# A change to a kernel

A Trainium2 kernel in raw Bass. Each change is traced through the code before it is run; then its result is given, and at the end why.

## The inputs

The reference program's inputs, by name, type and shape:

~~~text
x: float32 [8, 1024, 64]
adj: float32 [1024, 1024]
L0_gnn_H: float32 [1024, 64]
L0_gnn_W: float32 [64, 64]
L0_gnn_W_ind: float32 [64, 64]
L0_gnn_a_node: float32 [64]
L0_gnn_a_gn: float32 [64]
L0_gnn_a_ge: float32 [64]
L0_gnn_fcW: float32 [64, 128]
L0_gnn_fcb: float32 [128]
L0_gnn_av: float32 [128]
L1_gnn_node_embeddings: float32 [1024, 16]
L1_gnn_Wq: float32 [64, 64]
L1_gnn_bq: float32 [64]
L1_gnn_Wk: float32 [64, 64]
L1_gnn_bk: float32 [64]
L1_gnn_Wv: float32 [64, 64]
L2_gnn_embedding: float32 [1024, 16]
L2_gnn_weight: float32 [16, 3, 64, 64]
L2_gnn_bias: float32 [16, 64]
L3_gnn_net_params: float32 [8192]
~~~

## The kernel

This version passes the check below. Parts that the changes do not touch are left out, as marked.

~~~python
from contextlib import ExitStack
import concourse.bass as bass
from concourse import mybir
F32 = mybir.dt.float32
F32R = mybir.dt.float32r
BF16 = mybir.dt.bfloat16
I32 = mybir.dt.int32
ALU = mybir.AluOpType
ACT = mybir.ActivationFunctionType
AX = mybir.AxisListType
P = 128
B = 8
N = 1024
F = 64
E = 64
NT = N // P
BP = B // 2
BF = B * F
HALF = N // 2
D = 16
CHUNKS = 3
ROUND = CHUNKS * P
ROUNDS = -(-P * E // ROUND)
# ... lines 24 to 27 left out
C_ID = 0
C_ID2 = C_ID + P
C_ONE = C_ID2 + P
C_BEFORE = C_ONE + P
C_TRI = C_BEFORE + P
C_STEP = C_TRI + NT + 1
C_IOTA = C_STEP + ROUNDS + 1
C_PJ = C_IOTA + ROUND
C_M1 = C_PJ + CHUNKS * (ROUNDS + 1)
C_NEGH = C_M1 + 1
CW = C_NEGH + 2 * NT
# ... lines 39 to 44 left out
W_FCB = W_FC + 2 * P
# ... lines 46 to 55 left out
def program(nc, x_nat, x_tr, adj_tr, h_nat, h_tr, consts, weights, w01, w2, emb_bias, out):
    ctx = ExitStack()
    with ctx:
        def sb(name, shape, dt=F32):
            return ctx.enter_context(nc.sbuf_tensor(name, shape, dt))
        stage_sems = []
        def sem(name):
            stage_sems.append(nc.alloc_semaphore(name))
            return stage_sems[-1]
# ... lines 65 to 68 left out
        PS = ctx.enter_context(nc.psum_tensor("PS", [P, 8, 512], F32))
        ADJH = sb("ADJH", [P, NT, N], F32R)
        ADJL = sb("ADJL", [P, NT, N], F32R)
        CN = sb("CN", [P, CW])
        WT = sb("WT", [P, WW])
        SLOT = NT * BF
        SLOTS_IN_ARENA = 7
        arena_at = -(-nc.sbuf_base // 32) * 32
        arena = sb("arena", [P, SLOTS_IN_ARENA * SLOT])
        def rounded(name, column, shape):
            n = 1
            for k in shape[1:]:
                n *= k
            assert column + n <= SLOTS_IN_ARENA * SLOT
            return nc.alloc_sbuf_tensor_at(name, shape, F32R, offset=arena_at + 4 * column)
        def node_major(slot):
            return arena[:, slot * SLOT:(slot + 1) * SLOT].rearrange("p (t c) -> p t c", t=NT)
# ... lines 86 to 89 left out
        def bits(ap):
            return ap.bitcast(F32)
        def wt(at, n, rows=P):
# ... lines 93 to 95 left out
        def groups(ap):
            return ap.rearrange("p (b f) -> p b f", f=F)
        def spread(ap, n=F):
            return ap.unsqueeze(2).broadcast_to([ap.shape[0], ap.shape[1], n])
# ... lines 100 to 107 left out
        def link(dve, ins):
            ln_count[0] += 1
            ins.then_inc(ln_step, 1)
            dve.wait_ge(ln_step, ln_count[0])
# ... lines 112 to 115 left out
        def norm_scales(dve, n, at=0, sign=0.5):
# ... lines 117 to 139 left out
        def adjacent(pe, rest, t, acc, high, low, parts=None):
# ... lines 141 to 152 left out
        XN = node_major(5)
        XT = feature_major(0)
        HP = node_major(2)
# ... lines 156 to 170 left out
        LOT, HIT = (arena[:, 4 * SLOT + 3 * N + i * NT * (ROUNDS + 1):4 * SLOT + 3 * N + (i + 1) * NT * (ROUNDS + 1)]
# ... lines 172 to 182 left out
        first_i = sb("first_i", [1, NT + 1], I32)
# ... lines 184 to 188 left out
        HM = sb("HM", [P, NT, 17])
        edges_at, edge_cols = SLOT + SLOT // 2, BP * F
        AG, AGM, AEX, HE = (arena[:, edges_at + i * edge_cols:edges_at + (i + 1) * edge_cols].rearrange("p (q f) -> p q f", f=F)
# ... lines 192 to 195 left out
        SM = sb("SM", [P, 17])
        AGBD = sb("AGBD", [P, B, F])
        DG = arena[:, SLOT:SLOT + B * E].rearrange("p (b e) -> p b e", e=E)
# ... lines 199 to 204 stand in the diff
        consts_in, early_in, weights_in, x_in, hT_in, hN_in, one_ready = (
            sem(s) for s in ("consts_in", "early_in", "weights_in", "x_in", "hT_in", "hN_in", "one_ready"))
        xT_in = [sem(f"xT_in{q}") for q in range(BP)]
        adj_in = [sem(f"adj_in{i}") for i in range(4)]
# ... lines 209 to 214 left out
        hg_ready, hg_out = sem("hg_ready"), sem("hg_out")
        ind_ready, deg_ready, diag_ready, rdg_ready, ind_out = (
            sem(s) for s in ("ind_ready", "deg_ready", "diag_ready", "rdg_ready", "ind_out"))
        et_ready, et_outA, et_outD = sem("et_ready"), sem("et_outA"), sem("et_outD")
        rz_ready, agg_ready, agg_out, aex_done, he_ready = (
# ... lines 220 to 228 stand in the diff
        def turn_bank(q):
            return (0, 0, 4, 6)[q]
        def xw_bank(t):
# ... lines 232 to 234 left out
        with nc.Block() as block:
            @block.sync
            def _(sp):
                for q in range(BP):
                    sp.dma_start(XT[:, q, :], x_tr[q * P:(q + 1) * P, :]).then_inc(xT_in[q], 16)
                sp.dma_start(hN, h_nat.rearrange("(t p) e -> p t e", p=P)).then_inc(hN_in, 16)
                for t in range(NT):
# ... lines 242 to 247 stand in the diff
                pool.memset(AGBD[:, :, :], 0.0).then_inc(zero_set, 1)
                pool.memset(HM[:, :, :], 0.0).then_inc(zero_set, 1)
                pool.memset(zero16[:, :], 0.0).then_inc(zero_set, 1)
                pool.wait_ge(sl, 1)
                pool.memset(SM[0:64, 16:17], 1.0).then_inc(zero_set, 1)
                for t in range(NT):
# ... lines 254 to 259 stand in the diff
                act.dma_start(maskT, h_tr).then_inc(hT_in, 16)
                act.dma_start(CN[:, :], consts).then_inc(consts_in, 16)
                act.dma_start(WT[:, W_EARLY:WW], weights[:, W_EARLY:WW]).then_inc(weights_in, 16)
# ... lines 263 to 314 left out
                def industry_out(t):
                    act.wait_ge(rdg_ready, 1)
                    act.wait_ge(ind_ready, t + 1)
                    act.activation(IND[:, t, :], PS[:, ind_bank(t), :], ACT.Copy, bias=1.0,
                                   scale=rdg[:, t:t + 1]).then_inc(ind_out, 1)
# ... lines 320 to 340 left out
                for par in range(2):
                    act.activation(THE[:, par:BP:2, :], PS[:, 6 + par, 2 * P:4 * P].rearrange("p (a c) -> p a c", c=P), ACT.Tanh,
                                   bias=wt(W_FCB, 1)).then_inc(the_done, 1)
# ... lines 344 to 351 stand in the diff
                    dn[0] += 1
                    ins.then_inc(dstep, 1)
                    dve.wait_ge(dstep, dn[0])
# ... lines 355 to 361 left out
                def largest(q):
                    dve.wait_ge(lg_in, q + 1)
                    dve.tensor_reduce(nmx[:, q:q + 1], logit_banks(q).rearrange("p a n -> p (a n)"), AX.X, ALU.max,
                                      negate=True).then_inc(ex_max, 1)
# ... lines 366 to 393 left out
                dve.reciprocal(rZ[:, :], Zs[:, :]).then_inc(rz_ready, 1)
                rest_seen_in(0)
# ... lines 396 to 401 stand in the diff
                xw_low(1)
                dve.wait_ge(aex_done, 1)
                link(dve.tensor_scalar(AEX[:, :, :], AEX[:, :, :], 1.0, -1.0, ALU.min, ALU.add))
# ... lines 405 to 419 left out
                link(dve.tensor_tensor(AGM[:, :, :], AGM[:, :, :],
                                       wt(W_GE, F).unsqueeze(1).broadcast_to([P, BP, F]), ALU.mult))
                link(dve.tensor_reduce(ae[:, :], AGM[:, :, :], AX.X, ALU.add))
                dve.wait_ge(zero_set, 4)
# ... lines 424 to 430 stand in the diff
                link(dve.tensor_reduce(degH[:, :], hN, AX.X, ALU.add))
                link(dve.tensor_scalar(none[:, :], degH[:, :], 0.0, None, ALU.is_equal))
                dve.scalar_tensor_tensor(degE[:, :], none[:, :], float(E), degH[:, :], ALU.mult, ALU.add).then_inc(degT_ready, 1)
# ... lines 434 to 452 left out
                for par in range(2):
                    r = slice(64 * par, 64 * par + 64)
                    ins = dve.tensor_copy(SM[r, B + par:2 * B:2], PS[r, 5, 0:BP])
                link(ins)
                dve.tensor_tensor(DG[:, :, :], CN[:, C_ID2:C_ID2 + E].unsqueeze(1).broadcast_to([P, B, E]),
                                  spread(SM[:, B:2 * B], E), ALU.mult).then_inc(sm_ready, 1)
                link(dve.tensor_tensor(P1, P1, spread(degS[:, :], E), ALU.add))
                dve.tensor_tensor(P1, P1, eff.rearrange("p (t e) -> p t e", e=E), ALU.mult)
                for table, at in ((LOT, LO), (HIT, HI)):
                    dve.tensor_tensor(table.rearrange("p (t k) -> p t k", t=NT), spread(at[:, :], ROUNDS + 1),
# ... lines 463 to 473 stand in the diff
                    return pe.matmul(PS[:, 2 + t % 2, tile(q)], XT[:, q, tile(t)], wt(W_H, P), start=True, stop=True)
                def node_scores():
# ... lines 476 to 501 left out
                def logits(q):
                    if q == 0:
                        pe.wait_ge(mask_ready, 1)
                        pe.wait_ge(pick_ready, 2)
                        pe.wait_ge(low_out, 2)
                    if q >= 2:
                        pe.wait_ge(ex_done, q - 1)
                    for half in range(2):
                        s = slice(half * HALF, (half + 1) * HALF)
                        ins = pe.matmul(logit_banks(q)[:, half, :], PICK[:, tile(q)], TERMS[:, s], start=True, stop=True)
                    ins.then_inc(lg_in, 1)
# ... lines 513 to 577 left out
                def industry(t):
                    if t == 0:
                        pe.wait_ge(agg_out, 1)
                    if t == 2:
                        pe.wait_ge(diag_ready, 1)
                    if t >= 4:
                        pe.wait_ge(ind_out, t - 3)
                    adjacent(pe, rest, t, PS[:, ind_bank(t), :], lambda m: XWH[:, m, :],
                             lambda m: XWL[:, m, :]).then_inc(ind_ready, 1)
# ... lines 587 to 592 left out
                pe.wait_ge(kq_ready, 2)
                pe.matmul(PS[0:1, 5, 3 * P:3 * P + NT + 1], kq[:, :], CN[0:NT, C_TRI:C_TRI + NT + 1], start=True, stop=True).then_inc(kq_ready, 1)
                industry(1)
                pe.wait_ge(the_done, 2)
# ... lines 597 to 659 stand in the diff
                    ins.then_inc(r_ready, 1)
                def turn_nodes():
                    for c in range(CHUNKS):
                        ins = pe.transpose(PS[:, 6, tile(c)], NSF[:, c, :], ident)
# ... lines 664 to 668 left out
                def small_sums(t):
# ... lines 670 to 673 left out
                    ins.then_inc(small_ready, 1)
                def gather(t, c):
                    acc = PS[:, bank_of[c], :]
                    pe.matmul(acc, NSG[:, c, :], HPH[:, bass.ds(t, 1), :], start=True, stop=False, skip_group_check=True)
# ... lines 678 to 691 stand in the diff
                pe.wait_ge(selg_ready, 1)
                gather(0, B_)
                gather(0, A_)
# ... lines 695 to 698 left out
                for t in range(NT):
# ... lines 700 to 704 left out
                    with pe.Fori(first[t], first[t + 1]) as j:
                        k_next, t_next = next_round(j, t, first)
# ... lines 707 to 727 left out
                        scatter(C_)
                        for c in range(CHUNKS):
# ... lines 730 to 892 stand in the diff
        HRING = 3
        KP = sb("KP", [P, BP, NT, 2])
        th_diff, gT_r, iT_r, gT_o, iT_o, fc_ready, tn_done, av_done, kap_ready, gx_ready, kap_scaled, ig_scaled, ig_ready = (
            sem(s) for s in ("th_diff", "gT_r", "iT_r", "gT_o", "iT_o", "fc_ready", "tn_done", "av_done", "kap_ready",
# ... lines 897 to 902 left out
        with nc.Block() as block:
            @block.vector
            def _(dve):
# ... lines 906 to 911 left out
                for q in range(BP):
# ... lines 913 to 931 left out
                    centre, scale = x1_norm(dve, q, 1)
# ... lines 933 to 937 left out
            def _(pool):
                def apply_norm(q):
                    centre, scale = x1_norm(pool, q, 0)
                    norm_rstd(pool, 2 * NT, 2 * NT * q, q + 1)
                    centre().then_inc(x1_centredP, 1)
                    pool.wait_ge(x1_centredP, q + 1)
                    pool.wait_ge(ln_rstd, q + 1)
                    scale().then_inc(x1_doneP, 1)
                for q in range(BP):
                    pool.wait_ge(iT_r, q + 1)
                    pool.tensor_tensor(X1[:, :, tile(q)], IND[:, :, tile(q)], GN[:, :, tile(q)], ALU.subtract).then_inc(ig_ready, 1)
                    pool.wait_ge(gT_r, q + 1)
                    pool.wait_ge(ig_ready, q + 1)
                    pool.tensor_tensor(GN[:, :, tile(q)], GN[:, :, tile(q)], XN[:, :, tile(q)], ALU.add).then_inc(gx_ready, 1)
                    if q >= 2:
                        apply_norm(q - 2)
                apply_norm(BP - 2)
                apply_norm(BP - 1)
# ... lines 956 to 1032 left out
        NMX, ZZ, RZ = SMALLS
# ... lines 1034 to 1060 left out
        with nc.Block() as block:
            @block.sync
            def _(sp):
                sp.wait_ge(avn_ready, PAIRS)
                sp.dma_start(EB, emb_bias).then_inc(eb_in, 16)
                sp.dma_start(W2F, w2).then_inc(w_in, 16)
                sp.dma_start(W01F, w01).then_inc(w_in, 16)
# ... lines 1068 to 1111 left out
                            ins = pe.matmul(banks("S", 2 * i + par)[:, half, :], KT[q % 2][r, tile(m)], QT[q % 2][r, c],
                                            start=True, stop=True)
# ... lines 1114 to 1234 left out
            def _(dve):
# ... lines 1236 to 1255 left out
                for i in range(PAIRS + 1):
                    q, m = i // NT, i % NT
                    if i < PAIRS:
                        for par in range(2):
                            dve.wait_ge(s1_ready, 2 * i + par + 1)
                            dve.tensor_reduce(NMX[:, i, par:par + 1], banks("S", 2 * i + par), AX.XY, ALU.max,
                                              negate=True).then_inc(max_ready, 1)
# ... lines 1263 to 1280 left out
                centre, scale = norm_apply(dve, X1[:, 4:8, tile(BP - 1)], 2 * NT * (BP - 1) + 8, 4, 2)
                centre().then_inc(centredD, 1)
                dve.wait_ge(centredD, 1)
                dve.wait_ge(ln_rstd, 2 * BP)
                scale().then_inc(x2_doneD, 1)
# ... lines 1286 to 1292 stand in the diff
        AL = rounded("AL", SLOT, [P, NT, BF])
        GH = rounded("GH", 5 * SLOT, [P, BP, N])
        GL = rounded("GL", 6 * SLOT, [P, BP, N])
# ... lines 1296 to 1306 left out
        shift_ready, x3_done, n_h, n_l = (sem(s) for s in ("shift_ready", "x3_done", "n_h", "n_l"))
        xx_ready = sem("xx_ready")
        DH = 8
        DV = 5
# ... lines 1311 to 1318 stand in the diff
            rounds += [(t, j) for j in range(2)] + ([(t + 1, None)] if t + 1 < NT else []) + [(t, j) for j in range(2, UNITS)]
        def four_banks(t, j):
# ... lines 1321 to 1350 left out
        with nc.Block() as block:
            @block.sync
            def _(sp):
                def normalised(q):
                    if q == 0:
                        sp.wait_ge(x4_doneP, 1)
                        sp.wait_ge(x4_doneD, 1)
                    if q == 1:
                        sp.wait_ge(x4_doneP, 2)
                        sp.wait_ge(x4_doneA, NT)
                    if q == 2:
                        sp.wait_ge(x4_doneA, 3 * NT)
                    if q == 3:
                        sp.wait_ge(x4_doneP, 3)
                        sp.wait_ge(x4_doneD, 2)
                for b in range(B):
                    if b % 2 == 0:
                        normalised(b // 2)
                    sp.dma_start(out[b].rearrange("(t p) f -> p t f", p=P), X4[:, :, b * F:(b + 1) * F]).then_inc(stored, 16)
                sp.wait_ge(stored, 16 * B)
# ... lines 1371 to 1765 left out
        for at in (W_A16 + F * q, W_A16 + F * q + 32):
# ... lines 1767 to 1801 left out
~~~

## The check

Each version is built for the chip and then run in the instruction-level simulator with its race detector on. The run must end, and the outputs must be finite and agree with the reference within bounds. A version can fail by a data race, a semaphore race, a deadlock, NaN or inf, wrong values, a read of memory that it has not written, or a refusal by the build. The simulator fills memory that was never written with NaN and refuses most reads of bytes that still belong to an earlier tile.

## Change 1, to the kernel above

~~~diff
--- before.py
+++ after.py
@@ -199,6 +199,8 @@
         SEB = arena[:, SLOT + B * E:SLOT + 2 * B * E].rearrange("p (b e) -> p b e", e=E)
         LGM = arena[:, SLOT + 2 * B * E:SLOT + 4 * B * E].rearrange("p (a b e) -> p a b e", a=2, e=E)
         zero16 = sb("zero16", [P, 512], BF16)
+        spare_at = -(-nc.sbuf_base // 32) * 32
+        spare = sb("spare", [P, 2 * N + BF])
         ONR = rounded("ONR", 4 * SLOT + 2 * N, [P, P])
         rest_max = sb("rest_max", [P, NT + 1])
         has_rest = sb("has_rest", [1, 1], I32)
@@ -220,9 +222,53 @@
             sem(s) for s in ("rz_ready", "agg_ready", "agg_out", "aex_done", "he_ready"))
         heT_ready, heT_out, fce_ready, the_done, se_ready, sm_ready, seB_ready, seB_out = (
             sem(s) for s in ("heT_ready", "heT_out", "fce_ready", "the_done", "se_ready", "sm_ready", "seB_ready", "seB_out"))
-        zero_set, dstep, degT_ready, kq_ready, first_ready, sl = (
-            sem(s) for s in ("zero_set", "dstep", "degT_ready", "kq_ready", "first_ready", "sl"))
+        zero_set, dstep, degT_ready, kq_ready, first_ready, sl, agbd_ready, hm_ready = (
+            sem(s) for s in ("zero_set", "dstep", "degT_ready", "kq_ready", "first_ready", "sl", "agbd_ready", "hm_ready"))
         dn = [0]
+        GN = node_major(1)
+        HPH = rounded("HPH", 0, [P, NT, BF])
+        HPL = rounded("HPL", 2 * SLOT, [P, NT, BF])
+        S1 = arena[:, 6 * SLOT:6 * SLOT + CHUNKS * BF].rearrange("p (c k) -> p c k", k=BF)
+        AGS = nc.alloc_sbuf_tensor_at("AGS", [P, BF], F32R, offset=spare_at + 4 * (N))
+        AGM1 = nc.alloc_sbuf_tensor_at("AGM1", [P, BF], F32R, offset=spare_at + 4 * (N + BF))
+        SELF = nc.alloc_sbuf_tensor_at("SELF", [P, CHUNKS, P], F32R, offset=spare_at + 4 * (0))
+        SELG = nc.alloc_sbuf_tensor_at("SELG", [P, CHUNKS, P], F32R, offset=spare_at + 4 * (ROUND))
+        NSG = nc.alloc_sbuf_tensor_at("NSG", [P, CHUNKS, P], F32R, offset=spare_at + 4 * (2 * N))
+        S0 = arena[:, 4 * SLOT:4 * SLOT + CHUNKS * BF].rearrange("p (c k) -> p c k", k=BF)
+        NSF = arena[:, 4 * SLOT + CHUNKS * BF:4 * SLOT + CHUNKS * BF + ROUND].rearrange("p (c n) -> p c n", n=P)
+        EST = arena[:, 4 * SLOT + CHUNKS * BF + ROUND:4 * SLOT + CHUNKS * BF + 2 * ROUND].rearrange("p (c n) -> p c n", n=P)
+        NST = arena[:, 4 * SLOT + 3 * N + BF:4 * SLOT + 3 * N + BF + ROUND].rearrange("p (c n) -> p c n", n=P)
+        TS = sb("TS", [P, CHUNKS, 17])
+        LG = sb("LG", [P, CHUNKS, B])
+        TH = sb("TH", [P, CHUNKS, B])
+        XC = sb("XC", [P, CHUNKS, B])
+        BE = sb("BE", [P, CHUNKS, B])
+        CC = sb("CC", [P, CHUNKS, B])
+        ZS = sb("ZS", [P, NT, B])
+        iota = CN[:, C_IOTA:C_IOTA + ROUND].rearrange("p (c n) -> p c n", n=P)
+        SMALL_AT, ZN_AT = CHUNKS * E, 0
+        A_, B_, C_ = range(CHUNKS)
+        bank_of = (0, 1, 0)
+        fold_ready, agh_ready, agl_ready, agn_ready, hph_ready, hpl_ready = (
+            sem(s) for s in ("fold_ready", "agh_ready", "agl_ready", "agn_ready", "hph_ready", "hpl_ready"))
+        ns_half, ns_ready, r_ready, nt_ready, nst_out, est_ready, sT_ready, self_ready, nsg_ready, selg_ready, small_ready = (
+            sem(s) for s in ("ns_half", "ns_ready", "r_ready", "nt_ready", "nst_out", "est_ready", "sT_ready", "self_ready",
+                             "nsg_ready", "selg_ready", "small_ready"))
+        ts_ready, lg_ready, thh_ready, xc_ready, be_ready, cc_ready, gath_ready, m_ready, z_ready, e_ready, t_ready, w_ready = (
+            sem(s) for s in ("ts_ready", "lg_ready", "thh_ready", "xc_ready", "be_ready", "cc_ready", "gath_ready", "m_ready",
+                             "z_ready", "e_ready", "t_ready", "w_ready"))
+        acc_done, acc_out, rn_ready, g_done = (sem(s) for s in ("acc_done", "acc_out", "rn_ready", "g_done"))
+        def first_rounds(eng):
+            eng.wait_ge(first_ready, 1)
+            return [eng.value_load(first_i[0:1, t:t + 1], min_val=0, max_val=NT * ROUNDS) for t in range(NT + 1)]
+        def next_round(j, t, first):
+            k = nc.s_assert_within(j - first[t], 0, ROUNDS - 1, skip_runtime_bounds_check_because="a tile takes at most ROUNDS rounds")
+            if t + 1 == NT:
+                return k + 1, t
+            more = nc.s_assert_within(j + 1 < first[t + 1], 0, 1, skip_runtime_bounds_check_because="a comparison")
+            k_next = nc.s_assert_within((k + 1) * more, 0, ROUNDS, skip_runtime_bounds_check_because="k is at most ROUNDS - 1")
+            t_next = nc.s_assert_within(t + 1 - more, t, t + 1, skip_runtime_bounds_check_because="more is 0 or 1")
+            return k_next, t_next
         def logit_banks(q):
             return PS[:, 4 + 2 * (q % 2):6 + 2 * (q % 2), :]
         TURNS = (0, 2, 1, 3)
@@ -242,6 +288,10 @@
                     if t >= 4:
                         sp.wait_ge(adjl_ready, t - 3)
                     sp.dma_start(RAW[:, t % 4, :], adj_tr[t * P:(t + 1) * P, :]).then_inc(adj_in[t % 4], 16)
+                sp.wait_ge(ind_ready, NT)
+                sp.dma_start(XN.rearrange("p t (b f) -> p t b f", f=F),
+                             x_nat.rearrange("(t p) b f -> p t b f", p=P)).then_inc(x_in, 16)
+                sp.wait_ge(x_in, 16)
             @block.gpsimd
             def _(pool):
                 pool.memset(SM[:, :], 0.0).then_inc(sl, 1)
@@ -254,6 +304,29 @@
                     pool.wait_ge(adj_in[t % 4], 16 * (t // 4 + 1))
                     pool.wait_ge(adjh_ready, t + 1)
                     pool.tensor_tensor(ADJL[:, t, :], RAW[:, t % 4, :], bits(ADJH[:, t, :]), ALU.subtract).then_inc(adjl_ready, 1)
+                def low(t):
+                    pool.wait_ge(hph_ready, t + 1)
+                    pool.tensor_tensor(HPL[:, t, :], HP[:, t, :], bits(HPH[:, t, :]), ALU.subtract).then_inc(hpl_ready, 1)
+                low(0)
+                low(1)
+                first = first_rounds(pool)
+                for t in range(NT):
+                    with pool.Fori(first[t], first[t + 1]) as j:
+                        pool.wait_ge(xc_ready, j + 1)
+                        pool.wait_ge(acc_done, j + 1)
+                        pool.tensor_tensor(CC[:, :, :], XC[:, :, :], TS[:, :, 16:17].broadcast_to([P, CHUNKS, B]),
+                                           ALU.mult).then_inc(cc_ready, 1)
+                        pool.wait_ge(cc_ready, j + 1)
+                        for c in range(CHUNKS):
+                            pool.wait_ge(t_ready, CHUNKS * j + (c + 1))
+                            pool.tensor_tensor(groups(S1[:, c, :]), groups(S1[:, c, :]), spread(CC[:, c, :]),
+                                               ALU.mult).then_inc(w_ready, 1)
+                    if t + 2 < NT:
+                        low(t + 2)
+                    if t >= 1:
+                        pool.wait_ge(rn_ready, t)
+                        pool.tensor_tensor(groups(GN[:, t - 1, :]), groups(GN[:, t - 1, :]), spread(ZS[:, t - 1, :]),
+                                           ALU.mult).then_inc(g_done, 1)
             @block.scalar
             def _(act):
                 act.dma_start(WT[:, 0:W_EARLY], weights[:, 0:W_EARLY]).then_inc(early_in, 16)
@@ -344,8 +417,70 @@
                 industry_out(1)
                 act.wait_ge(seB_ready, 1)
                 act.activation(SEB[:, :, :], PS[:, 4, :].rearrange("p (b e) -> p b e", e=E), ACT.Copy).then_inc(seB_out, 1)
-                for t in range(2, NT):
-                    industry_out(t)
+                industry_out(2)
+                def high(t):
+                    act.activation(HPH[:, t, :], HP[:, t, :], ACT.Copy).then_inc(hph_ready, 1)
+                def edges_out(dst, done):
+                    act.activation(dst[:, :, :], PS[:, 6, 0:ROUND].rearrange("p (c n) -> p c n", n=P), ACT.Copy).then_inc(done, 1)
+                def nodes_copy():
+                    act.activation(NSG[:, :, :], NSF[:, :, :], ACT.Copy).then_inc(nsg_ready, 1)
+                def tanh():
+                    act.activation(TH[:, :, :], TS[:, :, 0:B], ACT.Tanh).then_inc(thh_ready, 1)
+                def sigmoid():
+                    act.activation(BE[:, :, :], TH[:, :, :], ACT.Copy, scale=0.5, bias=0.5).then_inc(be_ready, 1)
+                def likely():
+                    act.activation(XC[:, :, :], LG[:, :, :], ACT.Exp).then_inc(xc_ready, 1)
+                act.wait_ge(fold_ready, 1)
+                act.activation(AGS[:, :], PS[:, 7, :], ACT.Copy).then_inc(agh_ready, 1)
+                high(0)
+                first = first_rounds(act)
+                industry_out(3)
+                act.wait_ge(agl_ready, 1)
+                act.activation(AGM1[:, :], bits(AGS[:, :]), ACT.Copy, scale=-1.0).then_inc(agn_ready, 1)
+                high(1)
+                industry_out(4)
+                industry_out(5)
+                act.wait_ge(sT_ready, 1)
+                edges_out(SELF, self_ready)
+                nodes_copy()
+                edges_out(SELG, selg_ready)
+                industry_out(6)
+                act.wait_ge(ts_ready, 1)
+                tanh()
+                act.wait_ge(thh_ready, 1)
+                sigmoid()
+                act.wait_ge(lg_ready, 1)
+                likely()
+                industry_out(7)
+                for t in range(NT):
+                    with act.Fori(first[t], first[t + 1]) as j:
+                        def grow(c):
+                            act.wait_ge(z_ready, CHUNKS * j + (c + 1))
+                            act.activation(S1[:, c, :], S0[:, c, :], ACT.Exp, bias=CN[:, C_M1:C_M1 + 1]).then_inc(e_ready, 1)
+                        act.wait_ge(nt_ready, j + 1)
+                        act.wait_ge(acc_done, j + 1)
+                        act.activation(NST[:, :, :], PS[:, 6, 0:ROUND].rearrange("p (c n) -> p c n", n=P), ACT.Copy).then_inc(nst_out, 1)
+                        grow(A_)
+                        grow(B_)
+                        act.wait_ge(sT_ready, j + 2)
+                        act.wait_ge(small_ready, j + 1)
+                        edges_out(SELF, self_ready)
+                        act.wait_ge(gath_ready, CHUNKS * j + 3)
+                        nodes_copy()
+                        edges_out(SELG, selg_ready)
+                        grow(C_)
+                        act.wait_ge(ts_ready, j + 2)
+                        tanh()
+                        act.wait_ge(thh_ready, j + 2)
+                        sigmoid()
+                        act.wait_ge(lg_ready, j + 2)
+                        act.wait_ge(cc_ready, j + 1)
+                        likely()
+                    if t + 2 < NT:
+                        high(t + 2)
+                    act.wait_ge(acc_done, first[t + 1] + 1)
+                    act.activation(GN[:, t, :], PS[:, 4, :], ACT.Copy)
+                    act.activation(ZS[:, t, :], PS[:, 7, ZN_AT:ZN_AT + B], ACT.Copy).then_inc(acc_out, 1)
             @block.vector
             def _(dve):
                 def link(ins):
@@ -396,6 +531,20 @@
                 turned_copy(3)
                 for t in range(1, 5):
                     rest_seen_in(t)
+                def from_first(at):
+                    return dve.tensor_scalar(NSF[:, :, :], iota, LOT[:, bass.ds(at, 1)], None, ALU.is_ge)
+                def to_last(at):
+                    return dve.scalar_tensor_tensor(NSF[:, :, :], iota, HIT[:, bass.ds(at, 1)], NSF[:, :, :], ALU.is_lt, ALU.mult)
+                def edges(k):
+                    for c in range(CHUNKS):
+                        ins = dve.tensor_scalar(EST[:, c, :].rearrange("p (k e) -> p k e", k=2),
+                                                PS[:, 5, c * E:(c + 1) * E].unsqueeze(1).broadcast_to([P, 2, E]),
+                                                CN[:, bass.ds(C_PJ + CHUNKS * k + c, 1)], None, ALU.is_equal)
+                    ins.then_inc(est_ready, 1)
+                def small_out():
+                    dve.tensor_copy(TS[:, :, :], PS[:, 5, SMALL_AT:SMALL_AT + 17 * CHUNKS].rearrange("p (c k) -> p c k", k=17)).then_inc(ts_ready, 1)
+                def logits():
+                    dve.tensor_scalar(LG[:, :, :], TS[:, :, B:2 * B], 0.0, None, ALU.min).then_inc(lg_ready, 1)
                 dve.wait_ge(agg_out, 1)
                 link(dve.tensor_scalar(AGM[:, :, :], AG[:, :, :], -1.0, None, ALU.add))
                 xw_low(0)
@@ -424,7 +573,8 @@
                 for par in range(2):
                     r = slice(64 * par, 64 * par + 64)
                     dve.tensor_scalar(SM[r, par:B:2], ae[r, :], 0.5, None, ALU.mult)
-                    dve.tensor_copy(AGBD[r, par:B:2, :], AG[r, :, :])
+                    ins = dve.tensor_copy(AGBD[r, par:B:2, :], AG[r, :, :])
+                ins.then_inc(agbd_ready, 1)
                 dve.wait_ge(hN_in, 16)
                 link(dve.tensor_scalar(hN, hN, 0.0, None, ALU.is_gt))
                 dve.tensor_scalar(limN, hN, BIG, NEG, ALU.mult, ALU.add)
@@ -463,11 +613,70 @@
                                       CN[:, C_STEP:C_STEP + ROUNDS + 1].unsqueeze(1).broadcast_to([P, NT, ROUNDS + 1]), ALU.subtract)
                 dve.wait_ge(kq_ready, 3)
                 dve.tensor_copy(first_i[:, :], PS[0:1, 5, 3 * P:3 * P + NT + 1]).then_inc(first_ready, 1)
+                from_first(0).then_inc(ns_half, 1)
+                dve.wait_ge(ns_half, 1)
+                to_last(0).then_inc(ns_ready, 1)
+                first = first_rounds(dve)
                 dve.wait_ge(seB_out, 1)
                 for t in range(NT):
                     link(dve.tensor_tensor(LGM[:, t % 2, :, :], SEB[:, :, :],
                                            limN[:, t:t + 1, :].broadcast_to([P, B, E]), ALU.min))
-                    dve.tensor_reduce(HM[:, t, B:2 * B], LGM[:, t % 2, :, :], AX.X, ALU.max, negate=True)
+                    ins = dve.tensor_reduce(HM[:, t, B:2 * B], LGM[:, t % 2, :, :], AX.X, ALU.max, negate=True)
+                    if t == 2:
+                        dve.wait_ge(agh_ready, 1)
+                        dve.tensor_tensor(AGS[64:128, :], PS[64:128, 7, :], bits(AGS[64:128, :]), ALU.subtract).then_inc(agl_ready, 1)
+                    if t == 4:
+                        dve.wait_ge(r_ready, 1)
+                        edges(0)
+                ins.then_inc(hm_ready, 1)
+                dve.wait_ge(small_ready, 1)
+                small_out()
+                dve.wait_ge(ts_ready, 1)
+                logits()
+                for t in range(NT):
+                    with dve.Fori(first[t], first[t + 1]) as j:
+                        k_next, t_next = next_round(j, t, first)
+                        at = t_next * (ROUNDS + 1) + k_next
+                        def mix(c, nth):
+                            dve.wait_ge(gath_ready, CHUNKS * j + nth)
+                            dve.tensor_tensor(groups(S0[:, c, :]), groups(PS[:, bank_of[c], :]), spread(BE[:, c, :]),
+                                              ALU.mult).then_inc(m_ready, 1)
+                        def shift(c, nth):
+                            dve.wait_ge(m_ready, CHUNKS * j + nth)
+                            dve.tensor_tensor(S0[:, c, :], S0[:, c, :], PS[:, 2 + bank_of[c], :], ALU.add).then_inc(z_ready, 1)
+                        def bend(c):
+                            dve.wait_ge(e_ready, CHUNKS * j + (c + 1))
+                            dve.scalar_tensor_tensor(S1[:, c, :], S1[:, c, :], 1.0, S0[:, c, :], ALU.min, ALU.max).then_inc(t_ready, 1)
+                        dve.wait_ge(be_ready, j + 1)
+                        mix(B_, 1)
+                        mix(A_, 2)
+                        dve.wait_ge(selg_ready, j + 1)
+                        dve.wait_ge(nt_ready, j + 1)
+                        from_first(at).then_inc(ns_half, 1)
+                        shift(A_, 2)
+                        dve.wait_ge(ns_half, j + 2)
+                        to_last(at).then_inc(ns_ready, 1)
+                        shift(B_, 1)
+                        bend(A_)
+                        dve.wait_ge(r_ready, j + 2)
+                        dve.wait_ge(sT_ready, j + 1)
+                        edges(k_next)
+                        mix(C_, 3)
+                        bend(B_)
+                        shift(C_, 3)
+                        dve.wait_ge(small_ready, j + 2)
+                        dve.wait_ge(cc_ready, j + 1)
+                        small_out()
+                        bend(C_)
+                        dve.wait_ge(ts_ready, j + 2)
+                        logits()
+                    if t >= 1:
+                        dve.wait_ge(acc_out, t)
+                        dve.reciprocal(ZS[:, t - 1, :], ZS[:, t - 1, :]).then_inc(rn_ready, 1)
+                dve.wait_ge(acc_out, NT)
+                dve.reciprocal(ZS[:, NT - 1, :], ZS[:, NT - 1, :]).then_inc(rn_ready, 1)
+                dve.wait_ge(rn_ready, NT)
+                dve.tensor_tensor(groups(GN[:, NT - 1, :]), groups(GN[:, NT - 1, :]), spread(ZS[:, NT - 1, :]), ALU.mult)
             @block.tensor
             def _(pe):
                 def h_part(t, q):
@@ -597,63 +806,12 @@
                 for q in range(BP):
                     ins = pe.matmul(PS[:, 5, q:q + 1], THE[:, q, :], wt(W_AV, 1), start=True, stop=True)
                 ins.then_inc(se_ready, 1)
+                pe.wait_ge(agbd_ready, 1)
+                pe.matmul(PS[:, 7, :], CN[:, C_ID2:C_ID2 + P], AGBD[:, :, :].rearrange("p b f -> p (b f)"),
+                          start=True, stop=True).then_inc(fold_ready, 1)
                 industry(2)
                 pe.wait_ge(sm_ready, 1)
                 pe.matmul(PS[:, 4, :], ones, DG[:, :, :].rearrange("p b e -> p (b e)"), start=True, stop=True).then_inc(seB_ready, 1)
-                for t in range(3, NT):
-                    industry(t)
-        GN = node_major(1)
-        HPH = rounded("HPH", 0, [P, NT, BF])
-        HPL = rounded("HPL", 2 * SLOT, [P, NT, BF])
-        S1 = arena[:, 6 * SLOT:6 * SLOT + CHUNKS * BF].rearrange("p (c k) -> p c k", k=BF)
-        AGS = rounded("AGS", 6 * SLOT + CHUNKS * BF, [P, BF])
-        AGM1 = rounded("AGM1", 6 * SLOT + CHUNKS * BF + BF, [P, BF])
-        SELF = rounded("SELF", 6 * SLOT + CHUNKS * BF + 2 * BF, [P, CHUNKS, P])
-        SELG = rounded("SELG", 6 * SLOT + CHUNKS * BF + 2 * BF + ROUND, [P, CHUNKS, P])
-        NSG = rounded("NSG", 6 * SLOT + CHUNKS * BF + 2 * BF + 2 * ROUND, [P, CHUNKS, P])
-        S0 = arena[:, 4 * SLOT:4 * SLOT + CHUNKS * BF].rearrange("p (c k) -> p c k", k=BF)
-        NSF = arena[:, 4 * SLOT + CHUNKS * BF:4 * SLOT + CHUNKS * BF + ROUND].rearrange("p (c n) -> p c n", n=P)
-        EST = arena[:, 4 * SLOT + CHUNKS * BF + ROUND:4 * SLOT + CHUNKS * BF + 2 * ROUND].rearrange("p (c n) -> p c n", n=P)
-        NST = arena[:, 4 * SLOT + 3 * N + BF:4 * SLOT + 3 * N + BF + ROUND].rearrange("p (c n) -> p c n", n=P)
-        TS = sb("TS", [P, CHUNKS, 17])
-        LG = sb("LG", [P, CHUNKS, B])
-        TH = sb("TH", [P, CHUNKS, B])
-        XC = sb("XC", [P, CHUNKS, B])
-        BE = sb("BE", [P, CHUNKS, B])
-        CC = sb("CC", [P, CHUNKS, B])
-        ZS = sb("ZS", [P, NT, B])
-        iota = CN[:, C_IOTA:C_IOTA + ROUND].rearrange("p (c n) -> p c n", n=P)
-        SMALL_AT, ZN_AT = CHUNKS * E, 0
-        A_, B_, C_ = range(CHUNKS)
-        bank_of = (0, 1, 0)
-        fold_ready, agh_ready, agl_ready, agn_ready, hph_ready, hpl_ready = (
-            sem(s) for s in ("fold_ready", "agh_ready", "agl_ready", "agn_ready", "hph_ready", "hpl_ready"))
-        ns_half, ns_ready, r_ready, nt_ready, nst_out, est_ready, sT_ready, self_ready, nsg_ready, selg_ready, small_ready = (
-            sem(s) for s in ("ns_half", "ns_ready", "r_ready", "nt_ready", "nst_out", "est_ready", "sT_ready", "self_ready",
-                             "nsg_ready", "selg_ready", "small_ready"))
-        ts_ready, lg_ready, thh_ready, xc_ready, be_ready, cc_ready, gath_ready, m_ready, z_ready, e_ready, t_ready, w_ready = (
-            sem(s) for s in ("ts_ready", "lg_ready", "thh_ready", "xc_ready", "be_ready", "cc_ready", "gath_ready", "m_ready",
-                             "z_ready", "e_ready", "t_ready", "w_ready"))
-        acc_done, acc_out, rn_ready, g_done = (sem(s) for s in ("acc_done", "acc_out", "rn_ready", "g_done"))
-        def first_rounds(eng):
-            return [eng.value_load(first_i[0:1, t:t + 1], min_val=0, max_val=NT * ROUNDS) for t in range(NT + 1)]
-        def next_round(j, t, first):
-            k = nc.s_assert_within(j - first[t], 0, ROUNDS - 1, skip_runtime_bounds_check_because="a tile takes at most ROUNDS rounds")
-            if t + 1 == NT:
-                return k + 1, t
-            more = nc.s_assert_within(j + 1 < first[t + 1], 0, 1, skip_runtime_bounds_check_because="a comparison")
-            k_next = nc.s_assert_within((k + 1) * more, 0, ROUNDS, skip_runtime_bounds_check_because="k is at most ROUNDS - 1")
-            t_next = nc.s_assert_within(t + 1 - more, t, t + 1, skip_runtime_bounds_check_because="more is 0 or 1")
-            return k_next, t_next
-        with nc.Block() as block:
-            @block.sync
-            def _(sp):
-                sp.dma_start(XN.rearrange("p t (b f) -> p t b f", f=F),
-                             x_nat.rearrange("(t p) b f -> p t b f", p=P)).then_inc(x_in, 16)
-                sp.wait_ge(x_in, 16)
-            @block.tensor
-            def _(pe):
-                first = first_rounds(pe)
                 def edge_rows(t):
                     for c in range(CHUNKS):
                         ins = pe.matmul(PS[:, 5, c * E:(c + 1) * E], NSF[:, c, :], P1[:, bass.ds(t, 1), :], start=True, stop=True)
@@ -678,14 +836,21 @@
                     pe.matmul(acc, NSG[:, c, :], HPL[:, bass.ds(t, 1), :], start=False, stop=False, skip_group_check=True)
                     pe.matmul(acc, SELG[:, c, :], AGM1[:, :], start=False, stop=True, skip_group_check=True)
                     pe.matmul(PS[:, 2 + bank_of[c], :], SELG[:, c, :], AGS[:, :], start=True, stop=True).then_inc(gath_ready, 1)
-                pe.matmul(PS[:, 7, :], CN[:, C_ID2:C_ID2 + P], AGBD[:, :, :].rearrange("p b f -> p (b f)"),
-                          start=True, stop=True).then_inc(fold_ready, 1)
+                industry(3)
+                pe.wait_ge(seB_out, 1)
                 pe.wait_ge(ns_ready, 1)
                 edge_rows(0)
+                industry(4)
+                first = first_rounds(pe)
+                industry(5)
                 pe.wait_ge(est_ready, 1)
                 turn_edges()
+                industry(6)
                 pe.wait_ge(self_ready, 1)
+                pe.wait_ge(hm_ready, 1)
                 small_sums(0)
+                industry(7)
+                pe.wait_ge(ind_out, NT)
                 pe.wait_ge(agn_ready, 1)
                 pe.wait_ge(hpl_ready, 1)
                 pe.wait_ge(nsg_ready, 1)
@@ -730,163 +895,6 @@
                             ins = pe.matmul(PS[:, 7, ZN_AT:ZN_AT + B], NST[:, c, :], CC[:, c, :], start=False, stop=True,
                                             skip_group_check=True)
                         ins.then_inc(acc_done, 1)
-            @block.vector
-            def _(dve):
-                first = first_rounds(dve)
-                def from_first(at):
-                    return dve.tensor_scalar(NSF[:, :, :], iota, LOT[:, bass.ds(at, 1)], None, ALU.is_ge)
-                def to_last(at):
-                    return dve.scalar_tensor_tensor(NSF[:, :, :], iota, HIT[:, bass.ds(at, 1)], NSF[:, :, :], ALU.is_lt, ALU.mult)
-                def edges(k):
-                    for c in range(CHUNKS):
-                        ins = dve.tensor_scalar(EST[:, c, :].rearrange("p (k e) -> p k e", k=2),
-                                                PS[:, 5, c * E:(c + 1) * E].unsqueeze(1).broadcast_to([P, 2, E]),
-                                                CN[:, bass.ds(C_PJ + CHUNKS * k + c, 1)], None, ALU.is_equal)
-                    ins.then_inc(est_ready, 1)
-                def small_out():
-                    dve.tensor_copy(TS[:, :, :], PS[:, 5, SMALL_AT:SMALL_AT + 17 * CHUNKS].rearrange("p (c k) -> p c k", k=17)).then_inc(ts_ready, 1)
-                def logits():
-                    dve.tensor_scalar(LG[:, :, :], TS[:, :, B:2 * B], 0.0, None, ALU.min).then_inc(lg_ready, 1)
-                from_first(0).then_inc(ns_half, 1)
-                dve.wait_ge(ns_half, 1)
-                to_last(0).then_inc(ns_ready, 1)
-                dve.wait_ge(agh_ready, 1)
-                dve.tensor_tensor(AGS[64:128, :], PS[64:128, 7, :], bits(AGS[64:128, :]), ALU.subtract).then_inc(agl_ready, 1)
-                dve.wait_ge(r_ready, 1)
-                edges(0)
-                dve.wait_ge(small_ready, 1)
-                small_out()
-                dve.wait_ge(ts_ready, 1)
-                logits()
-                for t in range(NT):
-                    with dve.Fori(first[t], first[t + 1]) as j:
-                        k_next, t_next = next_round(j, t, first)
-                        at = t_next * (ROUNDS + 1) + k_next
-                        def mix(c, nth):
-                            dve.wait_ge(gath_ready, CHUNKS * j + nth)
-                            dve.tensor_tensor(groups(S0[:, c, :]), groups(PS[:, bank_of[c], :]), spread(BE[:, c, :]),
-                                              ALU.mult).then_inc(m_ready, 1)
-                        def shift(c, nth):
-                            dve.wait_ge(m_ready, CHUNKS * j + nth)
-                            dve.tensor_tensor(S0[:, c, :], S0[:, c, :], PS[:, 2 + bank_of[c], :], ALU.add).then_inc(z_ready, 1)
-                        def bend(c):
-                            dve.wait_ge(e_ready, CHUNKS * j + (c + 1))
-                            dve.scalar_tensor_tensor(S1[:, c, :], S1[:, c, :], 1.0, S0[:, c, :], ALU.min, ALU.max).then_inc(t_ready, 1)
-                        dve.wait_ge(be_ready, j + 1)
-                        mix(B_, 1)
-                        mix(A_, 2)
-                        dve.wait_ge(selg_ready, j + 1)
-                        dve.wait_ge(nt_ready, j + 1)
-                        from_first(at).then_inc(ns_half, 1)
-                        shift(A_, 2)
-                        dve.wait_ge(ns_half, j + 2)
-                        to_last(at).then_inc(ns_ready, 1)
-                        shift(B_, 1)
-                        bend(A_)
-                        dve.wait_ge(r_ready, j + 2)
-                        dve.wait_ge(sT_ready, j + 1)
-                        edges(k_next)
-                        mix(C_, 3)
-                        bend(B_)
-                        shift(C_, 3)
-                        dve.wait_ge(small_ready, j + 2)
-                        dve.wait_ge(cc_ready, j + 1)
-                        small_out()
-                        bend(C_)
-                        dve.wait_ge(ts_ready, j + 2)
-                        logits()
-                    if t >= 1:
-                        dve.wait_ge(acc_out, t)
-                        dve.reciprocal(ZS[:, t - 1, :], ZS[:, t - 1, :]).then_inc(rn_ready, 1)
-                dve.wait_ge(acc_out, NT)
-                dve.reciprocal(ZS[:, NT - 1, :], ZS[:, NT - 1, :]).then_inc(rn_ready, 1)
-                dve.wait_ge(rn_ready, NT)
-                dve.tensor_tensor(groups(GN[:, NT - 1, :]), groups(GN[:, NT - 1, :]), spread(ZS[:, NT - 1, :]), ALU.mult)
-            @block.scalar
-            def _(act):
-                first = first_rounds(act)
-                def high(t):
-                    act.activation(HPH[:, t, :], HP[:, t, :], ACT.Copy).then_inc(hph_ready, 1)
-                def edges_out(dst, done):
-                    act.activation(dst[:, :, :], PS[:, 6, 0:ROUND].rearrange("p (c n) -> p c n", n=P), ACT.Copy).then_inc(done, 1)
-                def nodes_copy():
-                    act.activation(NSG[:, :, :], NSF[:, :, :], ACT.Copy).then_inc(nsg_ready, 1)
-                def tanh():
-                    act.activation(TH[:, :, :], TS[:, :, 0:B], ACT.Tanh).then_inc(thh_ready, 1)
-                def sigmoid():
-                    act.activation(BE[:, :, :], TH[:, :, :], ACT.Copy, scale=0.5, bias=0.5).then_inc(be_ready, 1)
-                def likely():
-                    act.activation(XC[:, :, :], LG[:, :, :], ACT.Exp).then_inc(xc_ready, 1)
-                act.wait_ge(fold_ready, 1)
-                act.activation(AGS[:, :], PS[:, 7, :], ACT.Copy).then_inc(agh_ready, 1)
-                high(0)
-                act.wait_ge(agl_ready, 1)
-                act.activation(AGM1[:, :], bits(AGS[:, :]), ACT.Copy, scale=-1.0).then_inc(agn_ready, 1)
-                act.wait_ge(sT_ready, 1)
-                edges_out(SELF, self_ready)
-                nodes_copy()
-                edges_out(SELG, selg_ready)
-                high(1)
-                act.wait_ge(ts_ready, 1)
-                tanh()
-                act.wait_ge(thh_ready, 1)
-                sigmoid()
-                act.wait_ge(lg_ready, 1)
-                likely()
-                for t in range(NT):
-                    with act.Fori(first[t], first[t + 1]) as j:
-                        def grow(c):
-                            act.wait_ge(z_ready, CHUNKS * j + (c + 1))
-                            act.activation(S1[:, c, :], S0[:, c, :], ACT.Exp, bias=CN[:, C_M1:C_M1 + 1]).then_inc(e_ready, 1)
-                        act.wait_ge(nt_ready, j + 1)
-                        act.wait_ge(acc_done, j + 1)
-                        act.activation(NST[:, :, :], PS[:, 6, 0:ROUND].rearrange("p (c n) -> p c n", n=P), ACT.Copy).then_inc(nst_out, 1)
-                        grow(A_)
-                        grow(B_)
-                        act.wait_ge(sT_ready, j + 2)
-                        act.wait_ge(small_ready, j + 1)
-                        edges_out(SELF, self_ready)
-                        act.wait_ge(gath_ready, CHUNKS * j + 3)
-                        nodes_copy()
-                        edges_out(SELG, selg_ready)
-                        grow(C_)
-                        act.wait_ge(ts_ready, j + 2)
-                        tanh()
-                        act.wait_ge(thh_ready, j + 2)
-                        sigmoid()
-                        act.wait_ge(lg_ready, j + 2)
-                        act.wait_ge(cc_ready, j + 1)
-                        likely()
-                    if t + 2 < NT:
-                        high(t + 2)
-                    act.wait_ge(acc_done, first[t + 1] + 1)
-                    act.activation(GN[:, t, :], PS[:, 4, :], ACT.Copy)
-                    act.activation(ZS[:, t, :], PS[:, 7, ZN_AT:ZN_AT + B], ACT.Copy).then_inc(acc_out, 1)
-            @block.gpsimd
-            def _(pool):
-                first = first_rounds(pool)
-                def low(t):
-                    pool.wait_ge(hph_ready, t + 1)
-                    pool.tensor_tensor(HPL[:, t, :], HP[:, t, :], bits(HPH[:, t, :]), ALU.subtract).then_inc(hpl_ready, 1)
-                low(0)
-                low(1)
-                for t in range(NT):
-                    with pool.Fori(first[t], first[t + 1]) as j:
-                        pool.wait_ge(xc_ready, j + 1)
-                        pool.wait_ge(acc_done, j + 1)
-                        pool.tensor_tensor(CC[:, :, :], XC[:, :, :], TS[:, :, 16:17].broadcast_to([P, CHUNKS, B]),
-                                           ALU.mult).then_inc(cc_ready, 1)
-                        pool.wait_ge(cc_ready, j + 1)
-                        for c in range(CHUNKS):
-                            pool.wait_ge(t_ready, CHUNKS * j + (c + 1))
-                            pool.tensor_tensor(groups(S1[:, c, :]), groups(S1[:, c, :]), spread(CC[:, c, :]),
-                                               ALU.mult).then_inc(w_ready, 1)
-                    if t + 2 < NT:
-                        low(t + 2)
-                    if t >= 1:
-                        pool.wait_ge(rn_ready, t)
-                        pool.tensor_tensor(groups(GN[:, t - 1, :]), groups(GN[:, t - 1, :]), spread(ZS[:, t - 1, :]),
-                                           ALU.mult).then_inc(g_done, 1)
         FT = feature_major(0)
         X1 = node_major(3)
         TNH = feature_major(2)
@@ -1286,7 +1294,7 @@
         X2 = node_major(3)
         XA = node_major(4)
         X3 = node_major(3)
-        XX = sb("XX", [P, B, 2, F])
+        XX = spare[:, 0:N].rearrange("p (b k f) -> p b k f", b=B, f=F)
         ZH = rounded("ZH", 5 * SLOT, [P, NT, BF])
         ZL = rounded("ZL", 6 * SLOT, [P, NT, BF])
         AH = rounded("AH", 0, [P, NT, BF])
@@ -1311,8 +1319,8 @@
         DA = DH - DV
         UNITS = BP
         SYS = 4
-        SY = sb("SY", [P, SYS, 4 * F])
-        YP = [AGBD[:, :, :].rearrange("p b f -> p (b f)"), sb("YP", [P, BF])[:, :]]
+        SY = spare[:, N:2 * N].rearrange("p (i c) -> p i c", i=SYS)
+        YP = [AGBD[:, :, :].rearrange("p b f -> p (b f)"), spare[:, 2 * N:2 * N + BF]]
         NORMS = [(0, 2), (2, 2), (4, 2), (6, 1), (7, 1)]
         rounds = [(0, None)]
         for t in range(NT):
~~~

### Trace

1. The hunks, in order.
- New SBUF tensor `spare` [128, 2560] fp32, with `spare_at` computed before it.
- New semaphores `agbd_ready` and `hm_ready`. The round-stage names move up. AGS, AGM1, SELF, SELG and NSG move from arena slot 6 into `spare`. `first_rounds` gains `wait_ge(first_ready, 1)`.
- SP: the XN load (slot 5) moves here, behind `ind_ready >= 8`.
- Pool: `low` and the round loop move into the first block.
- ACT: the prologue is interleaved with `industry_out(2..7)`, then the loop follows.
- DVE: helper definitions, the `agbd_ready` increment, the prologue before, inside and after the LGM loop, `hm_ready` at the end of that loop, then the round loop.
- PE: the fold into bank 7 comes before `industry(2)`. The block boundary is removed. The prologue is interleaved with `industry(3..7)`.
- The old second-block bodies are deleted. XX, SY and YP[1] become views of `spare`.

2. Layout of `spare`, in columns. SELF takes 0..384, SELG 384..768, AGS 1024..1536, AGM1 1536..2048 and NSG 2048..2432. All fit in 2560 and none overlap. `spare` costs 10240 bytes per partition. XX (4096), SY (4096) and YP (2048) give back exactly 10240, so the total does not grow.

3. The removed boundary ordered every first-block access before every second-block access. Each moved access now needs its own chain of waits. The steps below take them in turn.

4. Deadlock. The fold waits for `agbd_ready`. DVE gives it before the hN lines, which come before `degT_ready` and `sm_ready`. ACT waits for `fold_ready` after `industry_out(2)`, and PE issues the fold before `industry(2)`.
`industry(4)` needs `ind_out >= 1`, `industry(5)` needs 2, `industry(6)` needs 3 and `industry(7)` needs 4.
ACT gives 3 before the fold wait and 4 after `first_rounds`.
`agl_ready` comes at DVE t=2 and needs only `seB_out` and `agh_ready`.
`edges(0)` at t=4 needs `r_ready`, from `edge_rows(0)`, which needs `ns_ready`, given before the LGM loop.
`sT_ready` needs `est_ready`, `self_ready` follows, and `hm_ready` comes at the end of the loop. ACT's `industry_out(6)` needs `ind_ready >= 7`, and PE issues `industry(6)` before its wait on `self_ready`. The printed waits form no cycle.

5. AGBD read by the fold. `agbd_ready` rides on the par=1 copy only. The par=0 copy is an earlier instruction on the same DVE queue, which the Trainium skill, "PSUM — Partial Sum Buffer", calls strict FIFO. The memset is covered by `dve.wait_ge(zero_set, 4)`. These two lines cover the read.

6. Bank 7. ACT's tanh reads `PS[:, 6 + par, ...]` and increments `the_done`. PE has `pe.wait_ge(the_done, 2)` before the fold, so the write follows those reads. ACT's read of bank 7 then precedes DVE's read through `agh_ready`. `ind_bank` is left out; whether an industry tile uses bank 6 or 7 cannot be read here.

7. Slot 1. Arena columns: DG 4096..4608, SEB 4608..5120, LGM 5120..6144, AG.. from 6144. GN[:, 0, :] is 4096..4608, and ACT writes it after `acc_done >= first[1] + 1`. PE reaches that point after `hm_ready`, so the DVE reads of SEB and LGM are done. HPH (slot 0, over XT) and HPL (over HP) depend on left-out readers of those slots.

8. Does PE's `edge_rows(0)` read P1 in order? PE runs `pe.wait_ge(seB_out, 1)`, `pe.wait_ge(ns_ready, 1)`, then reads `P1[:, bass.ds(t, 1), :]`. DVE writes P1 last with `dve.tensor_tensor(P1, P1, eff..., ALU.mult)`, which carries no increment. `ns_ready` is incremented by a later DVE instruction, `to_last(0)`. On an in-order queue that later completion covers the earlier write for a reader on another engine. The read rests on queue order and is counted as ordered.

9. Bank 5. `edge_rows(0)` writes columns 0..192. DVE read `PS[r, 5, 0:BP]` under `link`, and read columns 384..393 for `first_i` before `from_first(0)`. `ns_ready` follows both. `small_sums(0)` follows `est_ready`, so DVE's `edges(0)` reads of bank 5 are finished.

10. LOT and HIT, same engine. The DVE stream now reads:
`dve.tensor_tensor(table.rearrange(...), spread(at...), CN[...], ALU.subtract)` for LOT, then for HIT, with no `then_inc` and no `link`;
`dve.wait_ge(kq_ready, 3)`;
`dve.tensor_copy(first_i, ...).then_inc(first_ready, 1)`;
`from_first(0)`, which reads `LOT[:, bass.ds(0, 1)]` as a pointer scalar.
Which wait stands between the LOT write and this read? Only `kq_ready >= 3`. Its third increment is PE's matmul into `PS[0:1, 5, 3 * P:...]`, issued after `pe.wait_ge(kq_ready, 2)` and before `industry(1)`. `sm_ready` depends on `se_ready`, which PE gives after that matmul, and the LOT write stands after `sm_ready` on DVE. So the increment cannot follow the LOT write, and the wait says nothing about it.
DVE does not wait on `first_ready` here: `first = first_rounds(dve)` stands three lines later, after `to_last(0)`. In the passing version the block boundary lay between the write and the read.
The Trainium skill, "VectorE: DVE Perf Modes", states that a same-engine read after write is not made safe by the drain, and that the compiler treats it as needing a semaphore. It names the per-partition scalar operand as a stale case. It adds that one intervening DVE op removed the effect as measured, and two stand here (the HIT write and the `first_i` copy). On silicon the value may therefore arrive in time, but no semaphore orders the pair. The kernel's own habit, a wait such as `link` or `ns_half` between a same-engine write and its read, shows the order it is held to. This read of LOT is unordered on every schedule.

11. HIT. `to_last(0)` reads HIT after `dve.wait_ge(ns_half, 1)`, incremented by `from_first(0)`, which is later than the HIT write. That wait covers it, and covers NSF.

12. NSF, EST, NST in slot 4. NSF starts at 4·4096 + 1536 = 17920, and EST runs 18304..18688. ONR starts at 16384 + 2048 = 18432 and runs to 18560, inside EST. `edges(0)` writes EST while `industry(4..7)` is still running. Whether `adjacent` or another late matmul reads ONR is left out. NSF is now also written early, over whatever lines 156 to 182 place there. This is a possible second race and is not settled by printed lines.

13. ACT same-engine reads. AGM1 reads AGS after `agl_ready`, which follows `agh_ready`. `nodes_copy` reads NSF after `sT_ready`, which follows `ns_ready` through PE. Pool's `low(t)` waits on `hph_ready`. These hold.

14. XN load into slot 5. It waits for `ind_ready >= 8`, the last industry matmul. The readers in the next block stand behind that block's boundary and `x_in`.

15. Weighing. Space, legality and deadlock checks close on printed lines. The certain fault is step 10: `from_first(0)` reads LOT on DVE with no semaphore after LOT's write, since the boundary is gone and the `first_ready` wait comes too late. The slot 4 overlaps of step 12 rank below it as possible, and are of the same kind. The forecast is a data race reported by the detector.

Verdict before the run: it fails with a data race (chance of passing: 22 in 100).

### Result

The version failed with a data race.

~~~text
RaceCondition: Single-core race (core 0)
READ(arena) without proper synchronization with prior op WRITE(arena) which is DVE instruction #69, but this READ is only synchronized with DVE instructions through #67.
Prior Instruction I-1172 : DVE TensorTensor out=[dt.float32@arena_set+19456:[[28672, 128], [1, 184]]] in=[dt.float32@LO_set:[[8, 128], [1, 8], [0, 23]], dt.float32@CN_set+521:[[1014, 128], [0, 8], [1, 23]]] op=AluOpType.subtract 
Current Instruction I-1176 : DVE TensorScalarPtr out=[dt.float32@arena_set+17920:[[28672, 128], [1, 384]]] in=[dt.float32@CN_set+544:[[1014, 128], [1, 384]], dt.float32@arena_set+19456:[[28672, 128], [1, 1]]] op0=AluOpType.is_ge reverse0=False op1=AluOpType.bypass reverse1=False apply_transpose=False is_tensor_scalar_addr=False is_scalar_tensor_tensor=False is_tensor_tensor_scan=False negate_second_output=False  update:S[ns_half]++1
~~~

## Trying a fix

Step 10 found this: I-1172 (DVE #69) writes LOT at arena column 19456, and I-1176, `from_first(0)`, reads that column, covered only through #67. The repair can wait for a DVE increment at or after #69; `first_ready`, on the later `first_i` copy, covers LOT and HIT.

~~~diff
--- before.py
+++ after.py
@@ -614,4 +614,5 @@
                 dve.wait_ge(kq_ready, 3)
                 dve.tensor_copy(first_i[:, :], PS[0:1, 5, 3 * P:3 * P + NT + 1]).then_inc(first_ready, 1)
+                dve.wait_ge(first_ready, 1)
                 from_first(0).then_inc(ns_half, 1)
                 dve.wait_ge(ns_half, 1)
~~~

The `first_i` copy follows both table writes on DVE, so its completion orders them before `from_first(0)`. Its increment comes from an earlier instruction of the same queue, so the wait adds no cycle, and no space is taken. The main risk is a fault hidden behind this one: EST overlaps ONR in slot 4, and the readers of ONR, XT and HP are partly left out. That keeps the chance well below certain. Chance of passing: 69 in 100.

The patched version passed the check.

The run confirms the cause and the patch; the patched version was not run on a chip. The patch cures the fault with a real wait and keeps the whole change. It gives up only DVE's freedom to start `from_first(0)` before the `first_i` copy completes. Moving `first = first_rounds(dve)` above `from_first(0)` would supply the same wait. The forecast's doubt about readers of ONR, XT and HP rested on left-out lines, and the check reported nothing there.

## Why change 1 failed

The deciding rule behind the message: a read on the engine that wrote the bytes still needs a wait or an explicit drain that covers the write. Before the change, the block boundary supplied that order.

The Trainium skill, "VectorE: DVE Perf Modes", measures stale pointer scalars between consecutive DVE ops, but says one intervening op removes the effect. Two stand here, so on a chip the value likely arrives in time. The check asks for the wait all the same, and that page adds that AWS's compiler treats such a read as needing a semaphore.

The trace in hindsight. The trace's forecast was right, and step 10 decided it.

Step 4 is false in "needs only `seB_out` and `agh_ready`": DVE first also waits for `kq_ready >= 3`, `ns_half >= 1` and `first_ready >= 1`. No cycle follows from these.

Step 12 is false in saying that `edges(0)` writes EST while all of `industry(4..7)` is still running: PE runs `pe.wait_ge(est_ready, 1)` before `industry(6)` and `industry(7)`, so only tiles 4 and 5 can run beside that write. The overlap itself recounts correctly (ONR 18432..18560 inside EST 18304..18688). It stands unchanged in the patched version, where the check reported nothing. The same holds for the doubts about banks 6 and 7 (step 6) and slots 0 and 2 (step 7).

Steps 4, 6, 7, 12 and 13 rested on left-out lines, as did the dependence of `sm_ready` on `se_ready` in step 10. Step 15 is therefore false in saying that the deadlock check closes on printed lines: the increment of `sT_ready`, for one, is not printed.

To carry over. When a block boundary is removed and later code moves up into an engine's stream, list the earlier writes of the bytes that the moved code reads, on any engine and with or without an increment of their own. For each such read, including reads on the same engine, find a wait that is met only after that write or, where the write is a compute instruction's, a later compute instruction of the writing engine, directly or through other engines; on the same engine an explicit drain between the two serves too. A moved write needs the same check against earlier accesses of its bytes by other engines and, for a compute instruction on ACT, DVE or Pool, by its own engine.
